# A change to a kernel

A Trainium2 kernel in raw Bass. Each change is traced through the code before it is run; then its result is given, and at the end why.

## The inputs

From the reference program:

~~~python
kernel_name = 'mk_early_fusion_d1_tok_img768_r4_b605f3'
~~~

The reference program's inputs, by name, type and shape:

~~~text
x: float32 [32, 3, 96, 96]
txt: float32 [32, 128, 192]
L0_tok_ln_gamma: float32 [3840]
L0_tok_ln_beta: float32 [3840]
L0_tok_W: float32 [192, 3840]
L0_tok_b: float32 [192]
L0_attn_w_key: float32 [512, 192]
L0_attn_w_value: float32 [512, 192]
L0_attn_w_query: float32 [512, 192]
L0_attn_w_gate: float32 [8, 192]
L0_attn_w_out: float32 [192, 512]
L0_ffn_norm_w: float32 [192]
L0_ffn_router_w: float32 [8, 192]
L0_ffn_gate_w: float32 [8, 384, 192]
L0_ffn_up_w: float32 [8, 384, 192]
L0_ffn_down_w: float32 [8, 192, 384]
~~~

## The kernel

This version passes the check below. Parts that the changes do not touch are left out, as marked.

~~~python
from contextlib import ExitStack
import concourse.bass as bass
from concourse import mybir
ALU = mybir.AluOpType
ACT = mybir.ActivationFunctionType
AX = mybir.AxisListType
F32 = mybir.dt.float32
F32R = mybir.dt.float32r
BF16 = mybir.dt.bfloat16
I32 = mybir.dt.int32
U32 = mybir.dt.uint32
P = 128
B = 32
D = 192
DH = 96
GRID = 6
NPATCH = GRID * GRID
CH = 3
PARTS = 5
PFEAT = 16 * 16 * PARTS * CH
SEQ = 164
TQ = 4
TILES = SEQ // TQ
PTILES = NPATCH // TQ
CHUNK = 16
CT_TILES = CHUNK // TQ
CHUNKS = -(-SEQ // CHUNK)
NH = 8
DK = 64
SPAD = CHUNKS * CHUNK
NE = 8
DE = 384
FC = DE // P
REGION = TILES * P + P
SLOTS = TILES * 2 + NE
TAB = SLOTS + 2
D1 = P
D2 = D - P
LN_EPS = 1e-5
RMS_EPS = 1e-6
DECAY = 0.95
WRITE = 0.1
C_KEY, C_TOK = 0, CHUNKS
C_MASK = C_TOK + TILES
C_STAT = C_MASK + CHUNK
C_EXP = C_STAT + 24
C_SLOT = C_EXP + NE
C_ALL = C_SLOT + TAB
class Steps:
    def __init__(self, eng, sem):
        self.eng, self.sem, self.base, self.n = eng, sem, 0, 0
    def mark(self, ins):
        self.n += 1
        return ins.then_inc(self.sem, 1)
    def wait(self):
        self.eng.wait_ge(self.sem, self.base + self.n)
    def wait_apart(self):
        self.wait()
        self.eng.nop(nofuse=True)
    def link(self, ins):
        self.mark(ins)
        self.wait()
    def enter(self, trip, per_trip):
        self.start, self.per = self.base + self.n, per_trip
        self.base, self.n = trip * per_trip + self.start, 0
    def leave(self, trips):
        assert self.n == self.per, (self.n, self.per)
        self.base, self.n = self.start + trips * self.per, 0
def build(nc, x, txt, gamma, beta, W, bias, w_key, w_value, w_query, w_gate, w_out,
          norm_w, router_w, gate_w, up_w, down_w, consts, out):
    with ExitStack() as ctx:
        ctx.enter_context(nc.allow_non_contiguous_dma("small transposed parameters"))
        base0 = nc.sbuf_base + (-nc.sbuf_base) % 64
        top = [base0]
        def at(name, shape, dt, offset):
            return nc.alloc_sbuf_tensor_at(name, shape, dt, offset=offset)
        def room(nbytes):
            a = top[0]
            top[0] = a + nbytes + (-nbytes) % 32
            assert top[0] <= nc.sbuf_usable_end, (name_of, top[0])
            return a
        name_of = "sbuf"
        def sb(name, shape, dt=F32):
            n = 4 if dt != BF16 else 2
            for s in shape[1:]:
                n *= s
            return at(name, shape, dt, room(n))
        def sem(name):
            return ctx.enter_context(nc.semaphore(name))
        r_img = room(CH * 64 * 64 * 4)
# ... lines 91 to 113 left out
        hres = at("hres", [P, TILES * D], F32, r_hres)
# ... lines 115 to 120 left out
        r_act = room(2 * 2 * SPAD * NH * 4)
# ... lines 122 to 124 left out
        strip = [at(f"strip{i}", [P, CH, 4, P], F32, r_act + 6144 + 6144 * i) for i in range(2)]
        raw_d1 = at("raw_d1", [D1, NE, DE], F32, r_tail)
        raw_d2 = at("raw_d2", [D2, NE, DE], F32, r_act)
        xs = [at(f"xs{i}", [P, 2 * P], F32, r_act + 12288 + 1024 * i) for i in range(2)]
        r_ffn = r_xt + NE * FC * D * 4
        xh = [at(f"xh{i}", [P, 2 * P], F32R, r_ffn + 1024 * i) for i in range(2)]
        xl = [at(f"xl{i}", [P, 2 * P], F32R, r_ffn + 2048 + 1024 * i) for i in range(2)]
        sg = [at(f"sg{i}", [P, DE], F32, r_ffn + 4096 + 1536 * i) for i in range(2)]
        hh = [at(f"hh{i}", [P, DE], F32, r_ffn + 7168 + 1536 * i) for i in range(2)]
        hth = [at(f"hth{i}", [P, DE], F32R, r_ffn + 10240 + 1536 * i) for i in range(2)]
        htl = [at(f"htl{i}", [P, DE], F32R, r_ffn + 13312 + 1536 * i) for i in range(2)]
        ysb = [at(f"ysb{i}", [P, D], F32, r_ffn + 16384 + 768 * i) for i in range(2)]
        yg = [[at(f"yg{i}_{k}", [P, D], F32, r_act + 768 * (2 * i + k)) for k in range(2)] for i in range(4)]
        ofin = [at(f"ofin{i}", [P, D], F32, r_act + 6144 + 768 * i) for i in range(4)]
        oacc = [at(f"oacc{i}", [P, D], F32, r_act + 9216 + 768 * i) for i in range(4)]
        cst = sb("cst", [P, C_ALL])
        ident = sb("ident", [P, P])
        ltri = sb("ltri", [P, P], BF16)
# ... lines 143 to 164 left out
        idxf = sb("idxf", [P, TILES * 2])
        rankf = sb("rankf", [P, TILES * 2])
        r_small = room(4 * 1024)
# ... lines 168 to 174 left out
        posu = [sb(f"posu{p}", [P, 8], U32) for p in range(2)]
        arow = sb("arow", [P, D])
        crow = sb("crow", [P, D])
        xf = [[at(f"xf{p}_{j}", [P, D], F32, r_img + 43008 + 768 * (4 * p + j)) for j in range(4)] for p in range(2)]
        h2 = [[at(f"h2_{p}_{j}", [P, D], F32, r_img + 20480 * p + 768 * j) for j in range(4)] for p in range(2)]
        kc = [at(f"kc{p}", [DH, 4, P], F32, r_img + 16384 + 2048 * p) for p in range(2)]
        x0 = [at(f"x0_{j}", [P, D], F32, r_img + 4096 + 768 * j) for j in range(2)]
        x0n = [at(f"x0n_{j}", [P, D], F32, r_img + 6144 + 768 * j) for j in range(2)]
        x0T = at("x0T", [DH, 2, SPAD], F32, r_img + 8192)
        zrow = at("zrow", [P, D], F32, r_small + 3072)
        tmp = [at(f"tmp{i}", [P, D], F32, r_small + 768 * i) for i in range(2)]
        top_small, top[0] = top[0], r_act + 14336
        tab = sb("tab", [P, 2, TAB], I32)
        slotf = sb("slotf", [P, 3, TAB])
        tabf = sb("tabf", [P, TAB, NE])
        ypj = at("ypj", [P, TILES * 2, NE], F32, top[0] - TAB * NE * 4)
        ct = sb("ct", [P, 8, NE])
        cti = sb("cti", [P, 2, NE], I32)
        wts = sb("wts", [P, TILES * 2])
        esum = sb("esum", [P, TILES])
        ypos = sb("ypos", [P, TILES * 2])
        yposu = sb("yposu", [P, TILES * 2], U32)
        assert top[0] <= r_act + 2 * 2 * SPAD * NH * 4
        top[0] = top_small
        ygi = [sb(f"ygi{i}", [P, 2], U32) for i in range(4)]
        disp = nc.dram_tensor("disp", [(NE + 1) * REGION, D], F32, kind="Internal").ap()
        ydram = nc.dram_tensor("ydram", [SLOTS * P, D], F32, kind="Internal").ap()
        bank = [ctx.enter_context(nc.psum_tensor(f"bank{i}", [P, 512], F32)) for i in range(8)]
        s_attw, s_wraw, s_gam, s_bet, s_cst, s_par = (sem(n) for n in (
            "attn_weights_in", "patch_weights_in", "gamma_in", "beta_in", "consts_in", "params_in"))
# ... lines 205 to 223 left out
        s_o, s_h2, s_nu, s_ns = sem("attn_mm"), sem("h2_ready"), sem("state_mm"), sem("state_ready")
# ... lines 225 to 230 left out
        s_xs = [sem(f"xs_in{i}") for i in range(2)]
        s_ys = [sem(f"y_stored{i}") for i in range(2)]
        s_xst, s_xh, s_xlo, s_gu, s_sg, s_hh = (sem(n) for n in (
            "xsT_mm", "xsT_high", "xsT_low", "gate_up_mm", "silu", "hidden"))
        s_ht, s_hth, s_htl, s_dn, s_y = (sem(n) for n in (
            "hiddenT_mm", "hiddenT_high", "hiddenT_low", "down_mm", "y_ready"))
        s_exp, s_w, s_yp = sem("softmax_exp"), sem("weights_ready"), sem("y_positions")
        s_ygi = sem("gather_index")
        s_yg = [sem(f"gathered{i}") for i in range(4)]
        s_fin = sem("final_ready")
        s_out = [sem(f"out_stored{i}") for i in range(4)]
        txt_q = txt.rearrange("b (n q) d -> q b n d", q=TQ)
        out_t = out.rearrange("b s d -> s b d")
        hres3 = hres.rearrange("p (n d) -> p n d", d=D)
        block = ctx.enter_context(nc.Block())
        def part_of(dr, s):
            return (1 if s == 0 else 3) if dr <= 0 else (4 if s == 0 else 2)
        wv5 = wraw[:].rearrange("p m (y x c) -> p m y x c", y=16, x=16)
        def pipeline(eng, step, parts, ahead):
            first, last = -max(ahead), SLOTS - 1 - min(ahead)
            lo = -min(ahead) + (-min(ahead)) % 2
            n = (SLOTS - max(ahead) - lo) // 2
            def there(k):
                return "".join(p for p, a in zip(parts, ahead) if 0 <= k + a < SLOTS)
            for k in range(first, lo):
                step(k, k % 2, there(k))
            with eng.Fori(0, n) as i:
                for b in range(2):
                    step(2 * i + (lo + b), b)
            for k in range(lo + 2 * n, last + 1):
                step(k, k % 2, there(k))
        def around(c):
            def tiles(k):
                return min(CT_TILES, TILES - CT_TILES * k) if 0 <= k < CHUNKS else 0
            return tuple(tiles(c + k) if isinstance(c, int) else CT_TILES for k in (-1, 1, 2))
        def experts_out(eng, side):
            done = s_eout[side]
            for n in range(32 + 12):
                eng.wait_ge(s_et, n + 1)
                b = bank[n % 4]
                if n < 32:
                    col, half, rows = DE * (n // 2), n % 2, (D1, D2)[n % 2]
                    src, nw = b[0:rows, 0:DE], nwab[0:rows, half:half + 1]
                    hi = (wb if half else wa_h)[0:rows, col:col + DE]
                    lo = wb[D2:P, col:col + DE] if half else wa_l[:, col:col + DE]
                    if side:
                        ins = nc.scalar.activation(hi, src, ACT.Copy, scale=nw)
                    else:
                        eng.wait_ge(s_eout[1], n + 1)
                        ins = nc.vector.scalar_tensor_tensor(out=lo, in0=src, scalar=nw, in1=hi.bitcast(F32),
                                                             op0=ALU.mult, op1=ALU.subtract)
                else:
                    col = 2 * D * (n - 32)
                    hi, lo = wd_h[:, col:col + 2 * D], wd_l[:, col:col + 2 * D]
                    if side:
                        ins = nc.scalar.copy(hi, b[:, 0:2 * D])
                    else:
                        eng.wait_ge(s_eout[1], n + 1)
                        ins = nc.vector.tensor_tensor(lo, b[:, 0:2 * D], hi.bitcast(F32), ALU.subtract)
                ins.then_inc(done, 1)
        @block.sync
        def _(sp):
            sp.dma_start(wraw[:], W.rearrange("(m p) f -> p m f", p=DH)).then_inc(s_wraw, 16)
            sp.dma_start(bet[:], beta.partition_broadcast(DH)).then_inc(s_bet, 16)
            sp.dma_start(gam[:], gamma.partition_broadcast(DH)).then_inc(s_gam, 16)
            for c in range(CH):
                for ih in range(2):
                    for jh in range(2):
                        q = 32 * (2 * ih + jh)
                        r0, c0 = 8 - 8 * ih, 8 - 8 * jh
                        sp.dma_start(img[q:q + 32, c, r0:r0 + 56, c0:c0 + 56],
                                     x[:, c, 40 * ih:40 * ih + 56, 40 * jh:40 * jh + 56]).then_inc(s_img, 16)
            sp.wait_ge(s_wprep, 1)
            for q in range(TQ):
                sp.dma_start(hres3[32 * q:32 * q + 32, PTILES:TILES, :], txt_q[q]).then_inc(s_txt, 16)
            sp.wait_ge(s_it, 32)
            sp.wait_ge(s_sq, 18)
            sp.dma_start(x0[0][:], txt[0]).then_inc(s_x0, 16)
            sp.wait_ge(s_ptok, PTILES)
            for q in range(TQ):
                sp.dma_start(x0[1][PTILES * q:PTILES * q + PTILES, :],
                             hres3[32 * q:32 * q + 1, 0:PTILES, :]).then_inc(s_x0, 16)
            sp.wait_ge(s_pat, PTILES)
            sp.dma_start(raw_g[:], gate_w.rearrange("e (c f) d -> f (e c) d", f=P)).then_inc(s_rawg, 16)
            sp.dma_start(raw_u[:], up_w.rearrange("e (c f) d -> f (e c) d", f=P)).then_inc(s_rawg, 16)
            sp.wait_ge(s_kc, CHUNKS)
            sp.dma_start(raw_d2[:], down_w[:, D1:D].rearrange("e p f -> p e f")).then_inc(s_rawd, 16)
            sp.wait_ge(s_lg, CHUNKS)
            sp.dma_start(raw_d1[:], down_w[:, 0:D1].rearrange("e p f -> p e f")).then_inc(s_rawd, 16)
            sp.wait_ge(s_tab, 1)
            for e in range(NE):
                n = sp.value_load(cti[0:1, 1, e:e + 1], min_val=0, max_val=TILES * P)
                sp.dma_start(disp[bass.ds(n + e * REGION, P), :], zrow[:]).then_inc(s_zf, 16)
            sp.dma_start(disp[NE * REGION:NE * REGION + P, :], zrow[:]).then_inc(s_zf, 16)
            sp.wait_ge(s_zf, 16 * (NE + 1))
            for p in range(2):
                for j in range(4):
                    n = len([c for c in range(p, CHUNKS, 2) if 4 * c + j < TILES])
                    sp.wait_ge(s_scat[p][j], 32 * n)
            def load_slot(s, b, first=False):
                if not first:
                    sp.wait_ge(s_xst, s - 1)
                row = sp.value_load(tab[0:1, 0, bass.ds(s, 1)], min_val=0, max_val=NE * REGION)
                sp.dma_start(xs[b][:, 0:D], disp[bass.ds(row, P), :]).then_inc(s_xs[b], 16)
                sp.dma_start(xs[b][:, D:2 * P], disp[bass.ds(row, P), D1:D]).then_inc(s_xs[b], 16)
            load_slot(0, 0, True)
            load_slot(1, 1, True)
            with sp.Fori(0, SLOTS // 2 - 1) as i:
                for b in range(2):
                    load_slot(2 * i + 2 + b, b)
            def store_out(n, j):
                sp.wait_ge(s_fin, n + 1)
                sp.dma_start(out_t[bass.ds(n * TQ, TQ)], ofin[j][:]).then_inc(s_out[j], 16)
            with sp.Fori(0, TILES // 4) as i:
                for j in range(4):
                    store_out(4 * i + j, j)
            store_out(TILES - 1, 0)
            for j in range(4):
                sp.wait_ge(s_out[j], 16 * len(range(j, TILES, 4)) + 16)
        @block.scalar
        def _(act):
            steps = Steps(act, s_act)
# ... lines 353 to 355 left out
            act.dma_start(woraw[:], w_out.rearrange("(m p) f -> p m f", p=DH)).then_inc(s_attw, 16)
            act.dma_start(cst[:], consts).then_inc(s_cst, 16)
            act.dma_start(biasc[:], bias.rearrange("(m p) -> p m", p=DH)).then_inc(s_par, 16)
            act.dma_start(nwc[:], norm_w.rearrange("(m p) -> p m", p=DH)).then_inc(s_par, 16)
            act.dma_start(nwab[:, 0:1], norm_w[0:D1].unsqueeze(1)).then_inc(s_par, 16)
            act.dma_start(nwab[0:D2, 1:2], norm_w[D1:D].unsqueeze(1)).then_inc(s_par, 16)
            for m in range(2):
                act.dma_start(wgT[:, m, :], w_gate[:, DH * m:DH * m + DH].rearrange("h p -> p h")).then_inc(s_par, 16)
# ... lines 364 to 407 left out
            def std1(c, nt):
                act.wait_ge(s_v1, c + 1)
                nc.scalar.activation(sc[:, 4:4 + nt], sc[:, 0:nt], ACT.Sqrt).then_inc(s_sd1, 1)
            def norm1(c, nt):
                act.wait_ge(s_r1, c + 1)
                for j in range(nt):
                    nc.scalar.activation(xn[j][:], hres[:, bass.ds((4 * c + j) * D, D)], ACT.Identity,
                                         scale=sc[:, 8 + j:9 + j], bias=sc[:, 12 + j:13 + j]).then_inc(s_xn, 1)
            def xT_out(c, par, nt):
                for k in range(-(-nt // 2)):
                    act.wait_ge(s_t, 2 * c + k + 1)
                    w = P * min(2, nt - 2 * k)
                    nc.scalar.copy(xT[par][:, :, 256 * k:256 * k + w],
                                   bank[1 + k][0:DH, :].rearrange("p (m s) -> p m s", m=2)[:, :, 0:w]).then_inc(s_xT, 1)
            def xfT_out(c, nt):
                for k in range(-(-nt // 2)):
                    act.wait_ge(s_t2, 2 * c + k + 1)
                    w = P * min(2, nt - 2 * k)
                    nc.scalar.copy(xfT[:, :, 256 * k:256 * k + w],
                                   bank[1 + k][0:DH, :].rearrange("p (m s) -> p m s", m=2)[:, :, 0:w]).then_inc(s_xfT, 1)
            def std2(c):
                act.wait_ge(s_v2, c + 1)
                nc.scalar.activation(sd2[:, 8:16], sd2[:, 0:8], ACT.Sqrt).then_inc(s_sd2, 1)
            def norm2(c, par, uses, nt):
                act.wait_ge(s_s2, c + 1)
                for j in range(nt):
                    if uses is not None:
                        act.wait_ge(s_scat[par][j], 32 * uses)
                    nc.scalar.activation(xf[par][j][:], h2[par][j][:], ACT.Identity,
                                         scale=sd2[:, 24 + j:25 + j], bias=sd2[:, 28 + j:29 + j]).then_inc(s_xf, 1)
            def keys(c, par, first=False):
                if not first:
                    act.wait_ge(s_rt, c - 1)
                for k, t in enumerate((keysT, valsT)):
                    ins = nc.scalar.copy(kc[par][:, 2 * k:2 * k + 2, :],
                                         t[:].rearrange("p m c s -> p m (c s)")[:, :, bass.ds(c * P, P)])
                ins.then_inc(s_kc, 1)
            def rows(c):
                act.wait_ge(s_rt, c + 1)
                nc.scalar.activation(crow[:], bank[7][:, D:2 * D], ACT.Copy, scale=kgate[:, bass.ds(c, 1)]).then_inc(s_cr, 1)
                nc.scalar.copy(arow[:], bank[7][:, 0:D]).then_inc(s_ar, 1)
# ... lines 449 to 482 left out
            experts_out(act, 1)
            act.wait_ge(s_w, 1)
            nc.scalar.activation(top8[:], top8[:], ACT.Exp).then_inc(s_exp, 1)
            def step(k, b, parts="xsht"):
                if "x" in parts:
                    act.wait_ge(s_xst, k + 3)
                    nc.scalar.copy(xh[b][:], bank[5][:, 0:2 * P]).then_inc(s_xh, 1)
                if "s" in parts:
                    act.wait_ge(s_gu, k + 2)
                    nc.scalar.activation(sg[1 - b][:], bank[2 * (1 - b)][:, 0:DE], ACT.Silu).then_inc(s_sg, 1)
                if "h" in parts:
                    act.wait_ge(s_ht, k + 1)
                    nc.scalar.copy(hth[b][:], bank[4][:, 0:DE]).then_inc(s_hth, 1)
                if "t" in parts:
                    act.wait_ge(s_y, k - 1)
                    act.dma_start(ydram[bass.ds((k - 2) * P, P), :], ysb[b][:]).then_inc(s_ys[b], 16)
            pipeline(act, step, "xsht", (2, 1, 0, -2))
        @block.gpsimd
        def _(pool):
            pool.memset(ident[:], 0.0).then_inc(s_pool, 1)
            pool.memset(onesb[:], 1.0).then_inc(s_pool, 1)
            pool.memset(ltri[:], 1.0).then_inc(s_pool, 1)
            pool.wait_ge(s_pool, 3)
            pool.affine_select(out=ident[:], in_=ident[:], compare_op=ALU.not_equal, fill=1.0, base=0,
                               pattern=[[-1, P]], channel_multiplier=1)
            pool.affine_select(out=ltri[:], in_=ltri[:], compare_op=ALU.is_gt, fill=0.0, base=0,
                               pattern=[[1, P]], channel_multiplier=-1).then_inc(s_cons, 1)
            pool.wait_ge(s_img, 16 * 12)
            pool.wait_ge(s_border, 1)
            for r in range(8):
                if r >= 2:
                    pool.wait_ge(s_it, 4 * (r - 1))
                for c in range(CH):
                    ins = pool.tensor_copy(strip[r % 2][:, c].rearrange("p m (y x) -> p m y x", y=8),
                                           img[:, c, 8 * r:8 * r + 8, :].rearrange("p y (m x) -> p m y x", m=4))
                ins.then_inc(s_strip, 1)
            def scatter(c, par, nt):
                pool.wait_ge(s_pos, c + 1)
                for j in range(nt):
                    pool.wait_ge(s_xf, 4 * c + j + 1)
                    pool.nop(nofuse=True)
                    for k in range(2):
                        pool.indirect_dma_start(disp, bass.IndirectOffsetOnAxis(
                            ap=posu[par][:, 2 * j + k:2 * j + k + 1], axis=0), xf[par][j][:], None
                            ).then_inc(s_scat[par][j], 16)
            with pool.Fori(0, 4) as i:
                scatter(2 * i, 0, 4)
                scatter(2 * i + 1, 1, 4)
            scatter(8, 0, 4)
            scatter(9, 1, 4)
            scatter(10, 0, 1)
            for b in range(2):
                pool.wait_ge(s_ys[b], 16 * SLOTS // 2 + 16)
            def gather(n, j, reuse):
                pool.wait_ge(s_ygi, n + 1)
                if reuse is not None:
                    pool.wait_ge(s_fin, reuse)
                pool.nop(nofuse=True)
                for k in range(2):
                    pool.indirect_dma_start(yg[j][k][:], None, ydram, bass.IndirectOffsetOnAxis(
                        ap=ygi[j][:, k:k + 1], axis=0)).then_inc(s_yg[j], 16)
            for j in range(4):
                gather(j, j, None)
            with pool.Fori(1, TILES // 4) as i:
                for j in range(4):
                    gather(4 * i + j, j, 4 * i + j - 3)
            gather(TILES - 1, 0, TILES - 4)
        @block.tensor
        def _(pe):
            pe.wait_ge(s_cons, 1)
# ... lines 553 to 653 left out
            def ranks(c, nt):
                pe.wait_ge(s_e, c + 1)
                w = 8 * nt
                pe.matmul(bank[3][:, 64:64 + w], ltri[:], eb[:, 0:nt, :], start=True, stop=False)
                pe.matmul(bank[3][:, 64:64 + w], onesb[:], ecum[:, 0:nt, :], start=False, stop=True).then_inc(s_pf, 1)
            def attend(c, par, tiles):
                for j in tiles:
                    o = bank[5 + j // 2][:, D * (j % 2):D * (j % 2) + D]
                    for m in range(2):
                        pe.matmul(o, xT[par][:, m, P * j:P * j + P], nst[:, m, :], start=(m == 0), stop=False)
                    pe.matmul(o, sm[:, P * j:P * j + P], crow[:], start=False, stop=True).then_inc(s_o, 1)
# ... lines 665 to 717 left out
            for n in range(44):
                if n >= 4:
                    pe.wait_ge(s_eout[0], n - 3)
                if n == 24:
                    for p in range(2):
                        for j in range(4):
                            pe.wait_ge(s_scat[p][j], 32 * len([c for c in range(p, CHUNKS, 2) if 4 * c + j < TILES]))
                b = bank[n % 4]
                if n < 32:
# ... lines 727 to 745 left out
            def step(k, b, parts="xght"):
                if "x" in parts:
                    pe.wait_ge(s_xs[b], 16 * (k - b + 4))
                    if not isinstance(k, int) or k >= -1:
                        pe.wait_ge(s_xlo, k + 2)
                    for m in range(2):
                        ins = pe.transpose(bank[5][:, P * m:P * m + P], xs[b][:, P * m:P * m + P], ident[:])
                    ins.then_inc(s_xst, 1)
                if "g" in parts:
                    o = 1 - b
                    e = pe.snap(gate_reg[o], min_val=0, max_val=NE - 1)
                    pe.wait_ge(s_xlo, k + 2)
                    for which in range(2):
                        cols = bass.ds(e * (2 * DE) + DE * which, DE)
                        acc = bank[2 * o + which][:, 0:DE]
                        pe.matmul(acc, xh[o][:, 0:P], wa_h[:, cols], start=True, stop=False)
                        pe.matmul(acc, xh[o][:, 0:P], wa_l[:, cols], start=False, stop=False)
                        pe.matmul(acc, xl[o][:, 0:P], wa_h[:, cols], start=False, stop=False)
                        pe.matmul(acc, xh[o][:, P:2 * P], wb[:, cols], start=False, stop=False)
                        ins = pe.matmul(acc, xl[o][0:D2, P:2 * P], wb[0:D2, cols], start=False, stop=True)
                    ins.then_inc(s_gu, 1)
                if "h" in parts:
                    pe.wait_ge(s_hh, k + 1)
                    if not isinstance(k, int) or k >= 1:
                        pe.wait_ge(s_htl, k)
                    for c in range(FC):
                        ins = pe.transpose(bank[4][:, P * c:P * c + P], hh[b][:, P * c:P * c + P], ident[:])
                    ins.then_inc(s_ht, 1)
                if "t" in parts:
                    o = 1 - b
                    e = pe.snap(down_reg[o], min_val=0, max_val=NE - 1)
                    pe.wait_ge(s_htl, k)
                    for c in range(FC):
                        cols = bass.ds(e * (FC * D) + c * D, D)
                        acc = bank[6 + o][:, 0:D]
                        pe.matmul(acc, hth[o][:, P * c:P * c + P], wd_h[:, cols], start=(c == 0), stop=False)
                        pe.matmul(acc, hth[o][:, P * c:P * c + P], wd_l[:, cols], start=False, stop=False)
                        ins = pe.matmul(acc, htl[o][:, P * c:P * c + P], wd_h[:, cols], start=False, stop=(c == FC - 1))
                    ins.then_inc(s_dn, 1)
                if "g" in parts:
                    pe.reg_mov(down_reg[1 - b], gate_reg[1 - b])
                    if not isinstance(k, int) or k + 3 < TAB:
                        pe.reg_load(gate_reg[1 - b], tab[0:1, 1, bass.ds(k + 3, 1)])
            pipeline(pe, step, "xght", (2, 1, 0, -1))
        @block.vector
        def _(v):
            st = Steps(v, s_dve)
            for k in s_ys + s_out:
                v.sem_inc(k, 16)
            for ih in range(2):
                v.memset(img[64 * ih:64 * ih + 64, :, 56 * ih:56 * ih + 8, :], 0.0)
# ... lines 797 to 835 left out
            def img_out(g):
                v.wait_ge(s_it, g + 1)
                v.tensor_copy(imgT[:, g // 4, g % 4, :, :],
                              bank[3 + g % 2][:, 0:CH * P].rearrange("p (c t) -> p c t", c=CH)).then_inc(s_itout, 1)
# ... lines 840 to 873 left out
            v.wait_ge(s_x0, 16 * 5)
            v.memset(x0T[:, :, SEQ:SPAD], 0.0)
            rows = (P, NPATCH)
            st.mark(v.memset(zrow[:], 0.0))
            st.mark(v.memset(sd2[:], 1.0))
            for k in range(2):
                st.mark(v.bn_stats(stats[0:rows[k], k, :], x0[k][0:rows[k], :]))
            st.wait()
            for k in range(2):
                st.mark(v.bn_aggr(mv[0:rows[k], k, :], stats[0:rows[k], k, :]))
            st.wait()
            for k in range(2):
                ins = v.tensor_scalar(sd2[0:rows[k], 16 + k:17 + k], mv[0:rows[k], k, 1:2], LN_EPS, None, ALU.add)
# ... lines 887 to 922 left out
            def ln1_add(c, nt):
                v.wait_ge(s_r1, c + 1)
                for j in range(nt):
                    t = hres[:, bass.ds((4 * c + j) * D, D)]
                    v.wait_ge(s_xn, 4 * c + j + 1)
                    st.mark(v.tensor_scalar(t, t, sc[:, 16 + j:17 + j], sc[:, 12 + j:13 + j], ALU.mult, ALU.add))
            def attend(c, nt, first=False):
                w = P * nt
                v.wait_ge(s_sc, c + 1)
                v.tensor_tensor(sm[:, 0:w].rearrange("p (t b) -> p t b", b=B),
                                bank[0][:, 0:w].rearrange("p (t b) -> p t b", b=B),
                                cst[:, C_MASK:C_MASK + TQ * nt].unsqueeze(2).to_broadcast([P, TQ * nt, B]),
                                ALU.mult).then_inc(s_sm, 1)
# ... lines 936 to 956 left out
            def places(c, par, nt, wait_e=None):
                v.wait_ge(s_pf, c + 1)
                v.wait_ge(s_e, c + 1)
                st.mark(v.tensor_copy(ecum[:, 0, :], ecum[:, 4, :]))
                fi = idxf[:, bass.ds(c * 8, 2 * nt)]
                rk = rankf[:, bass.ds(c * 8, 2 * nt)]
                st.link(v.tensor_tensor(ohm[:, 0:16 * nt].rearrange("p (j k e) -> p j k e", k=2, e=NE),
                                        oh[:, 0:16 * nt].rearrange("p (j k e) -> p j k e", k=2, e=NE),
# ... lines 965 to 967 left out
                st.link(v.scalar_tensor_tensor(out=posf[:, 0:2 * nt], in0=fi, scalar=float(REGION), in1=rk,
                                               op0=ALU.mult, op1=ALU.add))
                v.tensor_copy(posu[par][:, 0:2 * nt], posf[:, 0:2 * nt]).then_inc(s_pos, 1)
            def residual(c, par, nt):
                for j in range(nt):
                    v.wait_ge(s_o, 4 * c + min(j // 2 * 2 + 2, nt))
                    v.scalar_tensor_tensor(out=h2[par][j][:], in0=bank[5 + j // 2][:, D * (j % 2):D * (j % 2) + D],
                                           scalar=cst[:, bass.ds(4 * c + (j + C_TOK), 1)],
                                           in1=hres[:, bass.ds((4 * c + j) * D, D)], op0=ALU.mult, op1=ALU.add
                                           ).then_inc(s_h2, 1)
            def state(c):
                v.wait_ge(s_nu, c + 1)
                v.tensor_tensor(nst[:], nst[:], bank[4][0:DH, 0:384].rearrange("p (m d) -> p m d", m=2),
                                ALU.add).then_inc(s_ns, 1)
# ... lines 982 to 1066 left out
            st.mark(v.tensor_copy(tab[:, 0, :], slotf[:, 1, :]))
            v.tensor_copy(tab[:, 1, :], slotf[:, 0, :]).then_inc(s_tab, 1)
            st.wait()
            t3 = top8[:].rearrange("p (n e) -> p n e", e=8)
            st.link(v.tensor_copy(esum[:], t3[:, :, 0]))
            v.tensor_tensor(t3, t3, esum[:].unsqueeze(2).to_broadcast([P, TILES, 8]), ALU.subtract).then_inc(s_w, 1)
            for k in range(1):
                st.link(v.tensor_tensor(ypj[:], cst[:, C_EXP:C_EXP + NE].unsqueeze(1).to_broadcast([P, 2 * TILES, NE]),
                                        idxf[:].unsqueeze(2).to_broadcast([P, 2 * TILES, NE]), ALU.is_equal))
                st.link(v.tensor_tensor(ypj[:], ypj[:], fst.unsqueeze(1).to_broadcast([P, 2 * TILES, NE]), ALU.mult))
                st.link(v.tensor_reduce(ypos[:], ypj[:], AX.X, ALU.add))
                st.link(v.scalar_tensor_tensor(out=ypos[:], in0=ypos[:], scalar=float(P), in1=rankf[:],
                                               op0=ALU.mult, op1=ALU.add))
                st.link(v.tensor_copy(yposu[:], ypos[:]))
            experts_out(v, 0)
            v.wait_ge(s_exp, 1)
            st.link(v.tensor_reduce(esum[:], t3, AX.X, ALU.add))
            st.link(v.reciprocal(esum[:], esum[:]))
            st.link(v.tensor_tensor(wts[:].rearrange("p (n k) -> p n k", k=2), t3[:, :, 0:2],
                                    esum[:].unsqueeze(2).to_broadcast([P, TILES, 2]), ALU.mult))
            def step(k, b, parts="xght"):
                if "x" in parts:
                    v.wait_ge(s_xh, k + 3)
                    v.tensor_tensor(xl[b][:], bank[5][:, 0:2 * P], xh[b][:].bitcast(F32), ALU.subtract).then_inc(s_xlo, 1)
                if "g" in parts:
                    o = 1 - b
                    v.wait_ge(s_sg, k + 2)
                    v.tensor_tensor(hh[o][:], sg[o][:], bank[2 * o + 1][:, 0:DE], ALU.mult).then_inc(s_hh, 1)
                if "h" in parts:
                    v.wait_ge(s_hth, k + 1)
                    v.tensor_tensor(htl[b][:], bank[4][:, 0:DE], hth[b][:].bitcast(F32), ALU.subtract).then_inc(s_htl, 1)
                if "t" in parts:
                    o = 1 - b
                    v.wait_ge(s_dn, k)
                    v.wait_ge(s_ys[o], 8 * (k - 1 - o) + 16)
                    v.tensor_copy(ysb[o][:], bank[6 + o][:, 0:D]).then_inc(s_y, 1)
            pipeline(v, step, "xght", (2, 1, 0, -1))
            def index(n, j):
                v.tensor_copy(ygi[j][:], yposu[:, bass.ds(2 * n, 2)]).then_inc(s_ygi, 1)
            def combine(n, j, k, stored):
                v.wait_ge(s_yg[j], 32 * k)
                v.scalar_tensor_tensor(out=oacc[j][:], in0=yg[j][0][:], scalar=wts[:, bass.ds(2 * n, 1)],
                                       in1=hres[:, bass.ds(n * D, D)], op0=ALU.mult, op1=ALU.add).then_inc(s_h2, 1)
                v.wait_ge(s_h2, TILES + 1 + n)
                if stored is not None:
                    v.wait_ge(s_out[j], stored)
                v.scalar_tensor_tensor(out=ofin[j][:], in0=yg[j][1][:], scalar=wts[:, bass.ds(2 * n + 1, 1)],
                                       in1=oacc[j][:], op0=ALU.mult, op1=ALU.add).then_inc(s_fin, 1)
            for j in range(4):
                index(j, j)
            with v.Fori(0, TILES // 4 - 1) as i:
                for j in range(4):
                    combine(4 * i + j, j, i + 1, 16 * i + 16)
                    index(4 * i + 4 + j, j)
            for j in range(4):
                combine(TILES - 5 + j, j, TILES // 4, 16 * (TILES // 4))
                if j == 0:
                    index(TILES - 1, 0)
            combine(TILES - 1, 0, TILES // 4 + 1, 16 * (TILES // 4) + 16)
STEPS_PER_CHUNK = 52
_INS = ['x', 'txt', 'L0_tok_ln_gamma', 'L0_tok_ln_beta', 'L0_tok_W', 'L0_tok_b', 'L0_attn_w_key', 'L0_attn_w_value',
        'L0_attn_w_query', 'L0_attn_w_gate', 'L0_attn_w_out', 'L0_ffn_norm_w', 'L0_ffn_router_w', 'L0_ffn_gate_w',
        'L0_ffn_up_w', 'L0_ffn_down_w']
def shape_constants():
# ... lines 1131 to 1133 left out
    step = p % CHUNK
# ... lines 1135 to 1143 left out
        c[:, C_STAT + k] = 1.0 + inner
    c[:, C_EXP:C_EXP + NE] = np.arange(NE)
    c[:, C_SLOT:C_SLOT + TAB] = np.arange(TAB)
    return c.astype(np.float32)
def kernel(**inputs):
    import numpy as np
    import concourse.bacc as bacc
    from concourse.bass_utils import run_bass_kernel_spmd
    nc = bacc.Bacc("TRN2", target_bir_lowering=False, num_devices=1)
    arrays, args = {}, []
    for name in _INS:
        a = np.ascontiguousarray(inputs[name])
        arrays[f"in_{name}"] = a
        args.append(nc.dram_tensor(f"in_{name}", a.shape, mybir.dt.from_np(a.dtype), kind="ExternalInput").ap())
    arrays["in_consts"] = shape_constants()
    args.append(nc.dram_tensor("in_consts", (P, C_ALL), F32, kind="ExternalInput").ap())
    args.append(nc.dram_tensor("out_0", (B, SEQ, D), F32, kind="ExternalOutput").ap())
    build(nc, *args)
    r = run_bass_kernel_spmd(nc, [arrays], core_ids=[0])
    return r.results[0]["out_0"]
~~~

## The check

Each version is built for the chip and then run in the instruction-level simulator with its race detector on. The run must end, and the outputs must be finite and agree with the reference within bounds. A version can fail by a data race, a semaphore race, a deadlock, NaN or inf, wrong values, a read of memory that it has not written, or a refusal by the build. The simulator fills memory that was never written with NaN and refuses most reads of bytes that still belong to an earlier tile. The race detector takes semaphore waits and drains, with what follows from them, as order. Queue order serves between TensorE's matmuls and transposes, except in the row-tile case below; on another engine it does not order a compute instruction's write after an earlier compute instruction's read, whatever the distance. It also counts as data races, when nothing orders them, two engines on one PSUM bank and 32-partition quadrant, reads included; two matmuls from different row tiles of one tiling mode into one bank and quadrant; and two Pool instructions in which different Q7 cores both read or both write the same 16 partitions, the cores being counted from each operand's start partition. A wait on an engine's compute instruction covers its earlier compute instructions. Most reads of SBUF or PSUM bytes last written under another tensor's name are refused, padding included.

## Change 1, to the kernel above

~~~diff
--- before.py
+++ after.py
@@ -45,7 +45,12 @@
 C_STAT = C_MASK + CHUNK
 C_EXP = C_STAT + 24
 C_SLOT = C_EXP + NE
-C_ALL = C_SLOT + TAB
+C_DEST = C_SLOT + TAB
+C_PAD = C_DEST + TILES
+C_ALL = C_PAD + 2
+DROW = D + 3
+TOKENS = B * SEQ
+GROUP = 4
 class Steps:
     def __init__(self, eng, sem):
         self.eng, self.sem, self.base, self.n = eng, sem, 0, 0
@@ -125,7 +130,7 @@
         strip = [at(f"strip{i}", [P, CH, 4, P], F32, r_act + 6144 + 6144 * i) for i in range(2)]
         raw_d1 = at("raw_d1", [D1, NE, DE], F32, r_tail)
         raw_d2 = at("raw_d2", [D2, NE, DE], F32, r_act)
-        xs = [at(f"xs{i}", [P, 2 * P], F32, r_act + 12288 + 1024 * i) for i in range(2)]
+        dest = at("dest", [P, SLOTS], U32, r_act + 12288)
         r_ffn = r_xt + NE * FC * D * 4
         xh = [at(f"xh{i}", [P, 2 * P], F32R, r_ffn + 1024 * i) for i in range(2)]
         xl = [at(f"xl{i}", [P, 2 * P], F32R, r_ffn + 2048 + 1024 * i) for i in range(2)]
@@ -134,9 +139,7 @@
         hth = [at(f"hth{i}", [P, DE], F32R, r_ffn + 10240 + 1536 * i) for i in range(2)]
         htl = [at(f"htl{i}", [P, DE], F32R, r_ffn + 13312 + 1536 * i) for i in range(2)]
         ysb = [at(f"ysb{i}", [P, D], F32, r_ffn + 16384 + 768 * i) for i in range(2)]
-        yg = [[at(f"yg{i}_{k}", [P, D], F32, r_act + 768 * (2 * i + k)) for k in range(2)] for i in range(4)]
-        ofin = [at(f"ofin{i}", [P, D], F32, r_act + 6144 + 768 * i) for i in range(4)]
-        oacc = [at(f"oacc{i}", [P, D], F32, r_act + 9216 + 768 * i) for i in range(4)]
+        yall = at("yall", [P, TILES * 2 * D], F32, r_img)
         cst = sb("cst", [P, C_ALL])
         ident = sb("ident", [P, P])
         ltri = sb("ltri", [P, P], BF16)
@@ -175,30 +178,30 @@
         posu = [sb(f"posu{p}", [P, 8], U32) for p in range(2)]
         arow = sb("arow", [P, D])
         crow = sb("crow", [P, D])
-        xf = [[at(f"xf{p}_{j}", [P, D], F32, r_img + 43008 + 768 * (4 * p + j)) for j in range(4)] for p in range(2)]
+        xfd = [at(f"xf{p}", [P, CT_TILES, DROW], F32, r_img + CH * 64 * 64 * 4 - (2 - p) * (CT_TILES * DROW * 4 + 16))
+               for p in range(2)]
+        xf = [[xfd[p][:, j, 0:D] for j in range(CT_TILES)] for p in range(2)]
         h2 = [[at(f"h2_{p}_{j}", [P, D], F32, r_img + 20480 * p + 768 * j) for j in range(4)] for p in range(2)]
         kc = [at(f"kc{p}", [DH, 4, P], F32, r_img + 16384 + 2048 * p) for p in range(2)]
         x0 = [at(f"x0_{j}", [P, D], F32, r_img + 4096 + 768 * j) for j in range(2)]
         x0n = [at(f"x0n_{j}", [P, D], F32, r_img + 6144 + 768 * j) for j in range(2)]
         x0T = at("x0T", [DH, 2, SPAD], F32, r_img + 8192)
-        zrow = at("zrow", [P, D], F32, r_small + 3072)
+        zrow = at("zrow", [P, DROW], F32, r_small + 3072)
         tmp = [at(f"tmp{i}", [P, D], F32, r_small + 768 * i) for i in range(2)]
         top_small, top[0] = top[0], r_act + 14336
         tab = sb("tab", [P, 2, TAB], I32)
         slotf = sb("slotf", [P, 3, TAB])
         tabf = sb("tabf", [P, TAB, NE])
-        ypj = at("ypj", [P, TILES * 2, NE], F32, top[0] - TAB * NE * 4)
         ct = sb("ct", [P, 8, NE])
         cti = sb("cti", [P, 2, NE], I32)
         wts = sb("wts", [P, TILES * 2])
         esum = sb("esum", [P, TILES])
-        ypos = sb("ypos", [P, TILES * 2])
-        yposu = sb("yposu", [P, TILES * 2], U32)
         assert top[0] <= r_act + 2 * 2 * SPAD * NH * 4
         top[0] = top_small
-        ygi = [sb(f"ygi{i}", [P, 2], U32) for i in range(4)]
-        disp = nc.dram_tensor("disp", [(NE + 1) * REGION, D], F32, kind="Internal").ap()
-        ydram = nc.dram_tensor("ydram", [SLOTS * P, D], F32, kind="Internal").ap()
+        dnow = [at(f"dnow{i}", [P, 1], U32, r_act + 13760 + 32 * i) for i in range(2)]
+        xs = [sb("xs0", [P, 2 * P + 3]), at("xs1", [P, 2 * P + 3], F32, r_act + 12704)]
+        disp = nc.dram_tensor("disp", [(NE + 1) * REGION, DROW], F32, kind="Internal").ap()
+        ydram = nc.dram_tensor("ydram", [2 * TOKENS + 4 * P, D], F32, kind="Internal").ap()
         bank = [ctx.enter_context(nc.psum_tensor(f"bank{i}", [P, 512], F32)) for i in range(8)]
         s_attw, s_wraw, s_gam, s_bet, s_cst, s_par = (sem(n) for n in (
             "attn_weights_in", "patch_weights_in", "gamma_in", "beta_in", "consts_in", "params_in"))
@@ -234,11 +237,10 @@
             "xsT_mm", "xsT_high", "xsT_low", "gate_up_mm", "silu", "hidden"))
         s_ht, s_hth, s_htl, s_dn, s_y = (sem(n) for n in (
             "hiddenT_mm", "hiddenT_high", "hiddenT_low", "down_mm", "y_ready"))
-        s_exp, s_w, s_yp = sem("softmax_exp"), sem("weights_ready"), sem("y_positions")
-        s_ygi = sem("gather_index")
-        s_yg = [sem(f"gathered{i}") for i in range(4)]
-        s_fin = sem("final_ready")
-        s_out = [sem(f"out_stored{i}") for i in range(4)]
+        s_exp, s_w, s_dest, s_dnow = (sem(n) for n in (
+            "softmax_exp", "weights_ready", "result_rows", "result_rows_copied"))
+        s_yg = [sem(f"results_in{i}") for i in range(-(-TILES // GROUP))]
+        s_fin, s_out = sem("final_ready"), sem("out_stored")
         txt_q = txt.rearrange("b (n q) d -> q b n d", q=TQ)
         out_t = out.rearrange("b s d -> s b d")
         hres3 = hres.rearrange("p (n d) -> p n d", d=D)
@@ -246,9 +248,9 @@
         def part_of(dr, s):
             return (1 if s == 0 else 3) if dr <= 0 else (4 if s == 0 else 2)
         wv5 = wraw[:].rearrange("p m (y x c) -> p m y x c", y=16, x=16)
-        def pipeline(eng, step, parts, ahead):
+        def pipeline(eng, step, parts, ahead, peel=0):
             first, last = -max(ahead), SLOTS - 1 - min(ahead)
-            lo = -min(ahead) + (-min(ahead)) % 2
+            lo = -min(ahead) + (-min(ahead)) % 2 + peel
             n = (SLOTS - max(ahead) - lo) // 2
             def there(k):
                 return "".join(p for p, a in zip(parts, ahead) if 0 <= k + a < SLOTS)
@@ -288,6 +290,11 @@
                         eng.wait_ge(s_eout[1], n + 1)
                         ins = nc.vector.tensor_tensor(lo, b[:, 0:2 * D], hi.bitcast(F32), ALU.subtract)
                 ins.then_inc(done, 1)
+        def load_results(eng, t):
+            n = min(GROUP, TILES - t)
+            eng.dma_start(yall[:, 2 * D * t:2 * D * (t + n)].rearrange("p (n w) -> p n w", n=n),
+                          ydram[2 * P * t:2 * P * (t + n), :].rearrange("(n p k) d -> p n (k d)", p=P, k=2)
+                          ).then_inc(s_yg[t // GROUP], 16)
         @block.sync
         def _(sp):
             sp.dma_start(wraw[:], W.rearrange("(m p) f -> p m f", p=DH)).then_inc(s_wraw, 16)
@@ -330,23 +337,23 @@
             def load_slot(s, b, first=False):
                 if not first:
                     sp.wait_ge(s_xst, s - 1)
+                    sp.wait_ge(s_dest, s - 1)
                 row = sp.value_load(tab[0:1, 0, bass.ds(s, 1)], min_val=0, max_val=NE * REGION)
-                sp.dma_start(xs[b][:, 0:D], disp[bass.ds(row, P), :]).then_inc(s_xs[b], 16)
-                sp.dma_start(xs[b][:, D:2 * P], disp[bass.ds(row, P), D1:D]).then_inc(s_xs[b], 16)
+                sp.dma_start(xs[b][:, 0:D], disp[bass.ds(row, P), 0:D]).then_inc(s_xs[b], 16)
+                sp.dma_start(xs[b][:, D:2 * P + 3], disp[bass.ds(row, P), D1:DROW]).then_inc(s_xs[b], 16)
             load_slot(0, 0, True)
             load_slot(1, 1, True)
             with sp.Fori(0, SLOTS // 2 - 1) as i:
                 for b in range(2):
                     load_slot(2 * i + 2 + b, b)
-            def store_out(n, j):
+            for b in range(2):
+                sp.wait_ge(s_ys[b], 16 * SLOTS // 2)
+            for g in range(0, TILES, 2 * GROUP):
+                load_results(sp, g)
+            with sp.Fori(0, TILES) as n:
                 sp.wait_ge(s_fin, n + 1)
-                sp.dma_start(out_t[bass.ds(n * TQ, TQ)], ofin[j][:]).then_inc(s_out[j], 16)
-            with sp.Fori(0, TILES // 4) as i:
-                for j in range(4):
-                    store_out(4 * i + j, j)
-            store_out(TILES - 1, 0)
-            for j in range(4):
-                sp.wait_ge(s_out[j], 16 * len(range(j, TILES, 4)) + 16)
+                sp.dma_start(out_t[bass.ds(n * TQ, TQ)], hres[:, bass.ds(n * D, D)]).then_inc(s_out, 16)
+            sp.wait_ge(s_out, 16 * TILES)
         @block.scalar
         def _(act):
             steps = Steps(act, s_act)
@@ -483,7 +490,7 @@
             experts_out(act, 1)
             act.wait_ge(s_w, 1)
             nc.scalar.activation(top8[:], top8[:], ACT.Exp).then_inc(s_exp, 1)
-            def step(k, b, parts="xsht"):
+            def step(k, b, parts="xsh"):
                 if "x" in parts:
                     act.wait_ge(s_xst, k + 3)
                     nc.scalar.copy(xh[b][:], bank[5][:, 0:2 * P]).then_inc(s_xh, 1)
@@ -493,10 +500,11 @@
                 if "h" in parts:
                     act.wait_ge(s_ht, k + 1)
                     nc.scalar.copy(hth[b][:], bank[4][:, 0:DE]).then_inc(s_hth, 1)
-                if "t" in parts:
-                    act.wait_ge(s_y, k - 1)
-                    act.dma_start(ydram[bass.ds((k - 2) * P, P), :], ysb[b][:]).then_inc(s_ys[b], 16)
-            pipeline(act, step, "xsht", (2, 1, 0, -2))
+            pipeline(act, step, "xsh", (2, 1, 0))
+            for b in range(2):
+                act.wait_ge(s_ys[b], 16 * SLOTS // 2)
+            for g in range(GROUP, TILES, 2 * GROUP):
+                load_results(act, g)
         @block.gpsimd
         def _(pool):
             pool.memset(ident[:], 0.0).then_inc(s_pool, 1)
@@ -523,7 +531,7 @@
                     pool.nop(nofuse=True)
                     for k in range(2):
                         pool.indirect_dma_start(disp, bass.IndirectOffsetOnAxis(
-                            ap=posu[par][:, 2 * j + k:2 * j + k + 1], axis=0), xf[par][j][:], None
+                            ap=posu[par][:, 2 * j + k:2 * j + k + 1], axis=0), xfd[par][:, j, :], None
                             ).then_inc(s_scat[par][j], 16)
             with pool.Fori(0, 4) as i:
                 scatter(2 * i, 0, 4)
@@ -531,22 +539,16 @@
             scatter(8, 0, 4)
             scatter(9, 1, 4)
             scatter(10, 0, 1)
-            for b in range(2):
-                pool.wait_ge(s_ys[b], 16 * SLOTS // 2 + 16)
-            def gather(n, j, reuse):
-                pool.wait_ge(s_ygi, n + 1)
-                if reuse is not None:
-                    pool.wait_ge(s_fin, reuse)
+            def store(k, b):
+                pool.wait_ge(s_y, k + 1)
+                pool.tensor_copy(dnow[b][:], dest[:, bass.ds(k, 1)]).then_inc(s_dnow, 1)
+                pool.wait_ge(s_dnow, k + 1)
                 pool.nop(nofuse=True)
-                for k in range(2):
-                    pool.indirect_dma_start(yg[j][k][:], None, ydram, bass.IndirectOffsetOnAxis(
-                        ap=ygi[j][:, k:k + 1], axis=0)).then_inc(s_yg[j], 16)
-            for j in range(4):
-                gather(j, j, None)
-            with pool.Fori(1, TILES // 4) as i:
-                for j in range(4):
-                    gather(4 * i + j, j, 4 * i + j - 3)
-            gather(TILES - 1, 0, TILES - 4)
+                pool.indirect_dma_start(ydram, bass.IndirectOffsetOnAxis(ap=dnow[b][:], axis=0),
+                                        ysb[b][:], None).then_inc(s_ys[b], 16)
+            with pool.Fori(0, SLOTS // 2) as i:
+                for b in range(2):
+                    store(2 * i + b, b)
         @block.tensor
         def _(pe):
             pe.wait_ge(s_cons, 1)
@@ -718,7 +720,7 @@
             for n in range(44):
                 if n >= 4:
                     pe.wait_ge(s_eout[0], n - 3)
-                if n == 24:
+                if n == 20:
                     for p in range(2):
                         for j in range(4):
                             pe.wait_ge(s_scat[p][j], 32 * len([c for c in range(p, CHUNKS, 2) if 4 * c + j < TILES]))
@@ -790,7 +792,7 @@
         @block.vector
         def _(v):
             st = Steps(v, s_dve)
-            for k in s_ys + s_out:
+            for k in []:
                 v.sem_inc(k, 16)
             for ih in range(2):
                 v.memset(img[64 * ih:64 * ih + 64, :, 56 * ih:56 * ih + 8, :], 0.0)
@@ -874,7 +876,8 @@
             v.wait_ge(s_x0, 16 * 5)
             v.memset(x0T[:, :, SEQ:SPAD], 0.0)
             rows = (P, NPATCH)
-            st.mark(v.memset(zrow[:], 0.0))
+            st.link(v.memset(zrow[:], 0.0))
+            st.mark(v.tensor_copy(zrow[:, D + 1:DROW], cst[:, C_PAD:C_PAD + 2]))
             st.mark(v.memset(sd2[:], 1.0))
             for k in range(2):
                 st.mark(v.bn_stats(stats[0:rows[k], k, :], x0[k][0:rows[k], :]))
@@ -958,6 +961,10 @@
                 v.wait_ge(s_pf, c + 1)
                 v.wait_ge(s_e, c + 1)
                 st.mark(v.tensor_copy(ecum[:, 0, :], ecum[:, 4, :]))
+                st.mark(v.tensor_copy(xfd[par][:, 0:nt, D + 1:DROW],
+                                      cst[:, bass.ds(4 * c + C_DEST, nt)].unsqueeze(2).to_broadcast([P, nt, 2])))
+                st.mark(v.tensor_copy(xfd[par][:, 0:nt, D],
+                                      idxf[:, bass.ds(c * 8, 2 * nt)].rearrange("p (j k) -> p j k", k=2)[:, :, 0]))
                 fi = idxf[:, bass.ds(c * 8, 2 * nt)]
                 rk = rankf[:, bass.ds(c * 8, 2 * nt)]
                 st.link(v.tensor_tensor(ohm[:, 0:16 * nt].rearrange("p (j k e) -> p j k e", k=2, e=NE),
@@ -1070,14 +1077,6 @@
             t3 = top8[:].rearrange("p (n e) -> p n e", e=8)
             st.link(v.tensor_copy(esum[:], t3[:, :, 0]))
             v.tensor_tensor(t3, t3, esum[:].unsqueeze(2).to_broadcast([P, TILES, 8]), ALU.subtract).then_inc(s_w, 1)
-            for k in range(1):
-                st.link(v.tensor_tensor(ypj[:], cst[:, C_EXP:C_EXP + NE].unsqueeze(1).to_broadcast([P, 2 * TILES, NE]),
-                                        idxf[:].unsqueeze(2).to_broadcast([P, 2 * TILES, NE]), ALU.is_equal))
-                st.link(v.tensor_tensor(ypj[:], ypj[:], fst.unsqueeze(1).to_broadcast([P, 2 * TILES, NE]), ALU.mult))
-                st.link(v.tensor_reduce(ypos[:], ypj[:], AX.X, ALU.add))
-                st.link(v.scalar_tensor_tensor(out=ypos[:], in0=ypos[:], scalar=float(P), in1=rankf[:],
-                                               op0=ALU.mult, op1=ALU.add))
-                st.link(v.tensor_copy(yposu[:], ypos[:]))
             experts_out(v, 0)
             v.wait_ge(s_exp, 1)
             st.link(v.tensor_reduce(esum[:], t3, AX.X, ALU.add))
@@ -1086,6 +1085,11 @@
                                     esum[:].unsqueeze(2).to_broadcast([P, TILES, 2]), ALU.mult))
             def step(k, b, parts="xght"):
                 if "x" in parts:
+                    v.wait_ge(s_xst, k + 3)
+                    v.scalar_tensor_tensor(out=dest[:, bass.ds(k + 2, 1)], in0=xs[b][:, 2 * P:2 * P + 1],
+                                           scalar=slotf[:, 0, bass.ds(k + 2, 1)],
+                                           in1=xs[b][:, 2 * P + 1 + b:2 * P + 2 + b],
+                                           op0=ALU.not_equal, op1=ALU.add).then_inc(s_dest, 1)
                     v.wait_ge(s_xh, k + 3)
                     v.tensor_tensor(xl[b][:], bank[5][:, 0:2 * P], xh[b][:].bitcast(F32), ALU.subtract).then_inc(s_xlo, 1)
                 if "g" in parts:
@@ -1098,32 +1102,26 @@
                 if "t" in parts:
                     o = 1 - b
                     v.wait_ge(s_dn, k)
-                    v.wait_ge(s_ys[o], 8 * (k - 1 - o) + 16)
+                    if not isinstance(k, int) or k > 2:
+                        v.wait_ge(s_ys[o], 8 * (k - 1 - o))
                     v.tensor_copy(ysb[o][:], bank[6 + o][:, 0:D]).then_inc(s_y, 1)
-            pipeline(v, step, "xght", (2, 1, 0, -1))
-            def index(n, j):
-                v.tensor_copy(ygi[j][:], yposu[:, bass.ds(2 * n, 2)]).then_inc(s_ygi, 1)
-            def combine(n, j, k, stored):
-                v.wait_ge(s_yg[j], 32 * k)
-                v.scalar_tensor_tensor(out=oacc[j][:], in0=yg[j][0][:], scalar=wts[:, bass.ds(2 * n, 1)],
-                                       in1=hres[:, bass.ds(n * D, D)], op0=ALU.mult, op1=ALU.add).then_inc(s_h2, 1)
-                v.wait_ge(s_h2, TILES + 1 + n)
-                if stored is not None:
-                    v.wait_ge(s_out[j], stored)
-                v.scalar_tensor_tensor(out=ofin[j][:], in0=yg[j][1][:], scalar=wts[:, bass.ds(2 * n + 1, 1)],
-                                       in1=oacc[j][:], op0=ALU.mult, op1=ALU.add).then_inc(s_fin, 1)
-            for j in range(4):
-                index(j, j)
-            with v.Fori(0, TILES // 4 - 1) as i:
-                for j in range(4):
-                    combine(4 * i + j, j, i + 1, 16 * i + 16)
-                    index(4 * i + 4 + j, j)
-            for j in range(4):
-                combine(TILES - 5 + j, j, TILES // 4, 16 * (TILES // 4))
-                if j == 0:
-                    index(TILES - 1, 0)
-            combine(TILES - 1, 0, TILES // 4 + 1, 16 * (TILES // 4) + 16)
-STEPS_PER_CHUNK = 52
+            pipeline(v, step, "xght", (2, 1, 0, -1), peel=2)
+            for n in range(TILES):
+                if n % GROUP == 0:
+                    v.wait_ge(s_yg[n // GROUP], 16)
+                if n % 2 == 0:
+                    pair = range(n, min(n + 2, TILES))
+                    for k in range(2):
+                        for a in pair:
+                            t, y = hres[:, D * a:D * (a + 1)], yall[:, 2 * D * a + D * k:2 * D * a + D * k + D]
+                            ins = v.scalar_tensor_tensor(out=t, in0=y, scalar=wts[:, 2 * a + k:2 * a + k + 1], in1=t,
+                                                         op0=ALU.mult, op1=ALU.add)
+                            if k:
+                                ins.then_inc(s_fin, 1)
+                            else:
+                                st.mark(ins)
+                        st.wait()
+STEPS_PER_CHUNK = 54
 _INS = ['x', 'txt', 'L0_tok_ln_gamma', 'L0_tok_ln_beta', 'L0_tok_W', 'L0_tok_b', 'L0_attn_w_key', 'L0_attn_w_value',
         'L0_attn_w_query', 'L0_attn_w_gate', 'L0_attn_w_out', 'L0_ffn_norm_w', 'L0_ffn_router_w', 'L0_ffn_gate_w',
         'L0_ffn_up_w', 'L0_ffn_down_w']
@@ -1144,6 +1142,9 @@
         c[:, C_STAT + k] = 1.0 + inner
     c[:, C_EXP:C_EXP + NE] = np.arange(NE)
     c[:, C_SLOT:C_SLOT + TAB] = np.arange(TAB)
+    c[:, C_DEST:C_DEST + TILES] = 2 * (P * np.arange(TILES)[None] + p[:, None])
+    c[:, C_PAD] = 2 * (TOKENS + p)
+    c[:, C_PAD + 1] = 2 * (TOKENS + P + p)
     return c.astype(np.float32)
 def kernel(**inputs):
     import numpy as np
~~~

### Trace

1. Hunks in order.
   - Constants: `C_DEST` (41 columns), `C_PAD` (2), `DROW` = 195, `TOKENS` = 5248, `GROUP` = 4.
   - SBUF: `dest` takes the old `xs` bytes, `yg/ofin/oacc` go, `yall` sits at `r_img`, and `xfd` rows are 195 wide. `zrow` widens, `ypj/ypos/yposu/ygi` go, and `dnow` and new `xs` appear.
   - DRAM: `disp` rows widen, and `ydram` becomes token-ordered.
   - Semaphores: `s_dest`, `s_dnow`, `s_yg[11]` and a single `s_out`.
   - Code: `peel`, `load_results`, SP loads and final stores, ACT without "t", Pool `store`, PE wait at n=20, DVE `zrow`, `places`, `dest`, the combine, 54 steps, and the constants' values.

2. Sizes: TILES = 41, SLOTS = 90, TAB = 92, and `r_act` holds 22528 bytes.
   - `raw_d2` ends at 12288. `dest` is 360 bytes, to 12648. `xs1` is 1036 bytes from 12704, to 13740. `dnow` takes 4 bytes at 13760 and at 13792. The next area starts at 14336, so nothing overlaps.
   - From 14336 the total is 736+1120+2944+256+64+352+192 = 5664, under 8192.
   - The main area grows by about 1.1 KiB (`xs0` and `cst` against `ygi`); its total is not printed.

3. `xfd`: p=0 starts at 49152-6272 = 42880 and p=1 at 46016, ending at 49136. The start moves down by 128 bytes. Can expert weights land there too early? At 1536 bytes per two n, offset 43008 is 24576 + 12*1536, which matched the old n == 24 for `wa_l` in the upper half. The new start falls in the block written at n=22, and the wait at n == 20 precedes it. All scatters come from chunks that need nothing from this loop, so there is no cycle.

4. `places` writes `xfd[par]` columns 192..194 on DVE. Could the scatter of chunk c-2 still be reading? `norm2` on ACT waits `s_scat[par][j]` for each j before writing `xf`. The logits come from `xf`, and `places` waits `s_e` and `s_pf` for chunk c. The `picks` and `logits` lines are partly left out, but routing needs the normalised rows, so the order carries over. The scatter's own read waits `s_pos`, a later DVE instruction that covers the two copies. Two marks added make 52 into 54, matching `assert self.n == self.per`. `idxf` is read after the `s_e` wait; its writer is among the omitted `picks` lines, and a one-hot set for `s_e` presupposes it.

5. `zrow`: memset with `link`, then a copy into columns 193..194, so the overlapping writes are ordered. Its 780 bytes from `r_small`+3072 end at 3852, below 4096. The wait on `s_cst` before this point lies in omitted DVE lines. SP reads `zrow` after `s_tab`, which covers both writes.

6. Slot load: columns 192..258 take disp columns 128..194, 67 on each side. PE transposes columns 0..255, and 256..258 hold the first expert and two destinations. `xs[b]` reuse waits `s_xst` ≥ s-1 and `s_dest` ≥ s-1. For s=2 both are 1, meaning slot 0 is read; for s=89 both are 88, slot 87. DVE reads `xs` after `s_xst`, and PE had waited 16*(k-b+4), which for slot 0 is 32, both DMAs.

7. `dest` = (first expert != slot expert) + base. A first-choice row gets 2*token and a second-choice row 2*token+1. `slotf[:, 0]` is the expert, since `tab[:, 1]` is copied from it. It is needed on all partitions, and `tabf`, `fst` and `tab` are formed with 128. Padding rows get 2*(5248+p) for b=0 and 2*(5376+p) for b=1, plus 0 or 1; the highest is 11007, and `ydram` has 11008 rows. The operands are [P, 1] fp32 with U32 output, within exact range. The Trainium skill says a repeated index within one indirect scatter keeps one writer; each p is distinct here.

8. Do two stores in flight hit the same padding rows? Slots k and k+1 use different blocks. Slots k and k+2 share one. DVE's `ysb[o]` write for slot k+2 waits `s_ys[o]`: at step 3, slot 2, 8*(3-1-0) = 16; at step 4, slot 3, 8*(4-1-1) = 16; at step 90, slot 89, 8*88 = 704 = 16*44. Pool's `s_y` wait follows from this, so store k precedes store k+2. The same chain frees `dnow[b]`. Slots 0 and 1 skip the wait by `k > 2`.

9. `peel=2`: lo = 4, n = (90-2-4)//2 = 42, loop steps 4..87, tail 88..90, parity kept. ACT with (2, 1, 0): lo = 0, n = 44, loop 0..87, tail 88 and 89. Removing ACT's `s_y` wait could expose `sg` and `hth`. `hth[b]` for slot k waits `s_ht` k+1, and PE issued the down matmuls of slot k-2 one step earlier. The Trainium skill states that matmuls start and complete in program order. `sg[1-b]` waits `s_gu` k+2, after PE's wait on `s_hh` k. Neither relied on "t".

10. Pool `store`: `s_y` k+1 covers the earlier DVE `dest` write. The Pool copy increments `s_dnow`, the wait on k+1 precedes the DMA, and the copy is SBUF to SBUF.

11. End: `s_ys[b]` reaches 16*45 = 720, matching `16 * SLOTS // 2`. SP loads groups at 0, 8, ..., 40 and ACT at 4, ..., 36, eleven semaphores of 16 each. Row 256n+2p+k agrees with `dest`. `yall` is 62976 bytes, 13824 past `r_img`'s 49152. Everything the pipeline reads is finished by then; the neighbour's layout is in omitted lines, and only `hres` or `wts` there would matter. `wts` lies in `r_act`.

12. Combine: a pair's k=0 writes are marked, `st.wait()` follows, then k=1 reads and increments `s_fin` in tile order. SP waits n+1 and stores `hres`. `s_out` is waited only at its total, 656.

13. The riskiest new access is Pool's rewriting of `dnow` and the padding rows, closed by `v.wait_ge(s_ys[o], 8 * (k - 1 - o))`. The remaining doubt is unseen layout around `yall` and `xfd`. No printed line produces a failure, so the forecast is a pass.

Verdict before the run: it passes the check (chance of passing: 72 in 100).

### Result

The version passed the check.

## Why change 1 passed

A near version failed with a data race:

~~~text
RaceCondition: Single-core race (core 0)
WRITE(ydram) without proper synchronization with prior op WRITE(ydram) that updates y_stored0 to 704, but this WRITE only waited on y_stored0 >= 688. Both are SDMA packets (numbered per (queue, engine) ring, over the whole run, in the order their producers registered them): prior is packet #168 on SWDGE queue 0 (qPoolDynamic) engine 11; current is packet #169 on SWDGE queue 0 (qPoolDynamic) engine 0: different SDMA engines of one queue, and nothing but a waited semaphore orders packets across engines. Remedy: wait the earlier DMA's semaphore before issuing the later one, or keep every packet o [cut]
[cut]
~~~

From that version to this one (the hunks that bear on the fault; one other is left out):

~~~diff
--- before.py
+++ after.py
@@ -48,6 +48,6 @@
 C_DEST = C_SLOT + TAB
 C_PAD = C_DEST + TILES
-C_ALL = C_PAD + 1
-DROW = D + 2
+C_ALL = C_PAD + 2
+DROW = D + 3
 TOKENS = B * SEQ
 GROUP = 4
@@ -200,7 +200,7 @@
         top[0] = top_small
         dnow = [at(f"dnow{i}", [P, 1], U32, r_act + 13760 + 32 * i) for i in range(2)]
-        xs = [sb("xs0", [P, 2 * P + 2]), at("xs1", [P, 2 * P + 2], F32, r_act + 12704)]
+        xs = [sb("xs0", [P, 2 * P + 3]), at("xs1", [P, 2 * P + 3], F32, r_act + 12704)]
         disp = nc.dram_tensor("disp", [(NE + 1) * REGION, DROW], F32, kind="Internal").ap()
-        ydram = nc.dram_tensor("ydram", [2 * TOKENS + 2 * P, D], F32, kind="Internal").ap()
+        ydram = nc.dram_tensor("ydram", [2 * TOKENS + 4 * P, D], F32, kind="Internal").ap()
         bank = [ctx.enter_context(nc.psum_tensor(f"bank{i}", [P, 512], F32)) for i in range(8)]
         s_attw, s_wraw, s_gam, s_bet, s_cst, s_par = (sem(n) for n in (
@@ -341,5 +341,5 @@
                 row = sp.value_load(tab[0:1, 0, bass.ds(s, 1)], min_val=0, max_val=NE * REGION)
                 sp.dma_start(xs[b][:, 0:D], disp[bass.ds(row, P), 0:D]).then_inc(s_xs[b], 16)
-                sp.dma_start(xs[b][:, D:2 * P + 2], disp[bass.ds(row, P), D1:DROW]).then_inc(s_xs[b], 16)
+                sp.dma_start(xs[b][:, D:2 * P + 3], disp[bass.ds(row, P), D1:DROW]).then_inc(s_xs[b], 16)
             load_slot(0, 0, True)
             load_slot(1, 1, True)
@@ -878,5 +878,5 @@
             rows = (P, NPATCH)
             st.link(v.memset(zrow[:], 0.0))
-            st.mark(v.tensor_copy(zrow[:, D:D + 1], cst[:, C_PAD:C_PAD + 1]))
+            st.mark(v.tensor_copy(zrow[:, D + 1:DROW], cst[:, C_PAD:C_PAD + 2]))
             st.mark(v.memset(sd2[:], 1.0))
             for k in range(2):
@@ -962,6 +962,7 @@
                 v.wait_ge(s_e, c + 1)
                 st.mark(v.tensor_copy(ecum[:, 0, :], ecum[:, 4, :]))
-                st.mark(v.tensor_copy(xfd[par][:, 0:nt, D], cst[:, bass.ds(4 * c + C_DEST, nt)]))
-                st.mark(v.tensor_copy(xfd[par][:, 0:nt, D + 1],
+                st.mark(v.tensor_copy(xfd[par][:, 0:nt, D + 1:DROW],
+                                      cst[:, bass.ds(4 * c + C_DEST, nt)].unsqueeze(2).to_broadcast([P, nt, 2])))
+                st.mark(v.tensor_copy(xfd[par][:, 0:nt, D],
                                       idxf[:, bass.ds(c * 8, 2 * nt)].rearrange("p (j k) -> p j k", k=2)[:, :, 0]))
                 fi = idxf[:, bass.ds(c * 8, 2 * nt)]
@@ -1086,6 +1087,7 @@
                 if "x" in parts:
                     v.wait_ge(s_xst, k + 3)
-                    v.scalar_tensor_tensor(out=dest[:, bass.ds(k + 2, 1)], in0=xs[b][:, 2 * P + 1:2 * P + 2],
-                                           scalar=slotf[:, 0, bass.ds(k + 2, 1)], in1=xs[b][:, 2 * P:2 * P + 1],
+                    v.scalar_tensor_tensor(out=dest[:, bass.ds(k + 2, 1)], in0=xs[b][:, 2 * P:2 * P + 1],
+                                           scalar=slotf[:, 0, bass.ds(k + 2, 1)],
+                                           in1=xs[b][:, 2 * P + 1 + b:2 * P + 2 + b],
                                            op0=ALU.not_equal, op1=ALU.add).then_inc(s_dest, 1)
                     v.wait_ge(s_xh, k + 3)
@@ -1143,4 +1145,5 @@
     c[:, C_DEST:C_DEST + TILES] = 2 * (P * np.arange(TILES)[None] + p[:, None])
     c[:, C_PAD] = 2 * (TOKENS + p)
+    c[:, C_PAD + 1] = 2 * (TOKENS + P + p)
     return c.astype(np.float32)
 def kernel(**inputs):
~~~

The easiest break was padding: a slot's unused rows still have to be stored somewhere in `ydram`. Consecutive slots use different `ysb` buffers and semaphores, and Pool's `store` never waits for the previous slot's DMA. Slots k and k+2 are ordered instead through DVE's `v.wait_ge(s_ys[o], 8 * (k - 1 - o))`, which precedes the `s_y` increment that Pool awaits.

The near version had one padding block, `2 * (TOKENS + p)`, for both parities. Its message fits stores 86 and 87. Store 86 raises `y_stored0` to 16*44 = 704. Before store 87, the largest `y_stored0` wait in the chain is the one DVE met before filling `ysb[0]` for slot 86: 8*(87-1-0) = 688. DVE's own wait before filling `ysb[1]` for slot 87 is on the other parity. The slot pair is likely, since the message gives counts but no slots.

The passing version adds `c[:, C_PAD + 1] = 2 * (TOKENS + P + p)` and selects the column with `2 * P + 1 + b`. Neighbouring slots therefore pad disjoint rows, up to 11007 of 11008, and only slots of one parity, such as k and k+2, share a block.

The rule is in the message and the DMA page: only a waited semaphore orders packets across engines. `load_results` reads rows below 10496, so the near version's raced padding rows are never read (chip: not run).

The trace in hindsight. The forecast was right. Step 8 decided it: it asked whether two stores in flight hit the same padding rows and closed that with the parity blocks and the `s_ys` wait; its values 16, 16 and 704 recount correctly. Step 7 gives the matching bound, 11007 of 11008 rows. Steps 3, 4, 5, 7 and 11 leaned on left-out lines: the `wa_l` placement, the `picks` and `logits` order, the `s_cst` wait, the partitions of `slotf`, and the neighbour of `yall`. The pass settles for the simulator that none of these raised an error, and that the unprinted main SBUF total fits the build.

To carry over. When a gather is replaced by scattering results to their final rows, check where padding rows go: stores that no semaphore wait or drain orders must not share dump rows, even if nothing reads them.
